# A change to a kernel

A Trainium2 kernel in Tile for eight cores. Each change is traced through the code before it is run; then its result is given, and at the end why.

## The inputs

From the reference program:

~~~python
kernel_name = 'mk_seq_preln_d1_jaxref_r8_d2fe36'
~~~

The reference program's inputs, by name, type and shape, before any split over the cores:

~~~text
L0_attn_x: bfloat16 [32, 256, 128]
L0_attn_norm_weight: bfloat16 [128]
L0_attn_w_qkv: bfloat16 [3072, 128]
L0_attn_w_out: bfloat16 [128, 1024]
L0_attn_persist_mem: bfloat16 [16, 4, 64]
L0_ffn_wf: bfloat16 [128, 128]
L0_ffn_uf: bfloat16 [128, 128]
L0_ffn_bf: bfloat16 [128]
L0_ffn_wi: bfloat16 [128, 128]
L0_ffn_ui: bfloat16 [128, 128]
L0_ffn_bi: bfloat16 [128]
L0_ffn_wc: bfloat16 [128, 128]
L0_ffn_uc: bfloat16 [128, 128]
L0_ffn_bc: bfloat16 [128]
L0_ffn_wo: bfloat16 [128, 128]
L0_ffn_uo: bfloat16 [128, 128]
L0_ffn_bo: bfloat16 [128]
L0_ffn_in_c: bfloat16 [128]
~~~

## The kernel

This version passes the check below. Parts that the changes do not touch are left out, as marked.

~~~python
# ... lines 1 to 7 stand in the diff
F32 = mybir.dt.float32
GROUPS = [list(range(8))]
EPS_LN = 1e-5
EPS_RMS = float(np.finfo(np.float32).eps)
N, DH = 256, 64
NG = 8
def input_shard_spec():
    return {"L0_attn_persist_mem": (("core_a", "core_b", "hbm"), None, None)}
def _rope():
    inv = 1.0 / 10000.0 ** (np.arange(0, DH, 2, dtype=np.float32) / DH)
    fr = np.arange(N, dtype=np.float32)[:, None] * inv[None, :]
    fr = np.repeat(fr, 2, axis=-1)
    sgn = np.where(np.arange(DH) % 2 == 0, -1.0, 1.0)
    cos = np.cos(fr).T
    sin = (np.sin(fr) * sgn).T
    return np.concatenate([np.tile(cos, (2, 2)), np.tile(sin, (2, 2))], 1)
def _consts():
    ident = np.eye(128)
# ... lines 26 to 32 stand in the diff
    kk = np.zeros((128, 2, 32))
    for b in range(4):
        for h in range(2):
            mv[32 * b + 4 * h:32 * b + 4 * h + 4, 2 * b + h] = 1.0
        for j in range(8):
            rep[j, 32 * b + j] = 1.0
    for h in range(2):
        for m in range(4):
            kk[4 * h + m, h, 4 * h + m] = 1.0
    sel = np.zeros((128, 4, 128))
    for g in range(3):
        sel[g, :, 32 * g:32 * g + 32] = 1.0
    one0 = np.zeros((128, 128))
    one0[3, :] = 1.0
# ... lines 47 to 56 stand in the diff
        self.ops, self.banks = [], banks
    def op(self, eng, dur, fn, deps=(), prio=0.0, alloc=(), free=(), lat=0):
# ... lines 59 to 71 stand in the diff
        todo, done = list(self.ops), []
# ... lines 73 to 98 stand in the diff
def kernel(tc, ins, outs):
    nc = tc.nc
    x = ins["L0_attn_x"]
    out = outs[0]
    pid = nc.partition_id()
    rope_d = nc.inline_tensor(_rope().astype(ml_dtypes.bfloat16), name="rope")
    const_np, const2_np = _consts().astype(ml_dtypes.bfloat16), _consts2().astype(ml_dtypes.bfloat16)
    const_d = nc.inline_tensor(const_np, name="consts")
    const2_d = nc.inline_tensor(const2_np, name="consts2")
    class Bank:
        def __init__(self):
            self.first = None
        def mm(self, o, lhsT, rhs, stop=False):
            i = nc.tensor.matmul(o, lhsT=lhsT, rhs=rhs, start=self.first is None, stop=stop, skip_group_check=True)
# ... lines 113 to 119 stand in the diff
        tc.psum_pool(name="big", bufs=6) as pb,
        tc.psum_pool(name="scan", bufs=2) as pscan,
    ):
        B = {}
        T = {}
# ... lines 125 to 130 stand in the diff
        A2 = 1.0 + EPS_RMS
        xl = cp.tile([128, 4, 2, 128], BF, name="xl")
        xlv = x[0:4].rearrange("b (p a) f -> p b a f", a=2)
        cst = cp.tile([128, const_np.shape[1]], BF, name="cst")
        cst2 = cp.tile([128, const2_np.shape[1]], BF, name="cst2")
        nw = cp.tile([128, 1], BF, name="nw")
        nwf = cp.tile([128, 1], F32, name="nwf")
# ... lines 138 to 145 stand in the diff
        fw_names = ["wi", "wf", "wc", "ui", "uf", "uc", "wo", "uo"]
        fraw = cp.tile([128, 8, 128], BF, name="fraw")
        c0 = cp.tile([128, 1], BF, name="c0")
        xres = cp.tile([128, NG, 128], BF, name="xres")
        xrv = x[:, :, :].rearrange("(g t) (r n) f -> r t n g f", t=4, r=8)
        powt = cp.tile([128, 8], F32, name="powt")
        ones_col = cp.tile([128, 1], BF, name="ones_col")
        epst = cp.tile([128, 1], F32, name="epst")
        L = {}
# ... lines 155 to 263 stand in the diff
            bk = Bank()
            pt = take("pm")
            bk.mm(pt[:, 0:64], selrep, pm8[:], stop=True)
            for h in range(2):
                nc.tensor.matmul(pt[64 * h:64 * h + 64, 64:96], lhsT=pm8[:], rhs=selk[:, h], start=False, stop=True, skip_group_check=True, tile_position=(0, 64 * h))
        p1 = op(PE, 200, pm_mm, deps=[L["cst2"], L["pm"]], prio=-40, alloc=["pm"])
        def pm_ev():
            nc.vector.tensor_copy(pmK[:], B["pm"][:, 64:96])
            nc.vector.tensor_tensor(pmV[:], B["pm"][:, 0:64].unsqueeze(1).broadcast_to([128, 8, 64]), mkV.unsqueeze(2).broadcast_to([128, 8, 64]), ALU.mult)
        pm_ok = op(DVE, 700, pm_ev, deps=[p1], prio=-40, free=["pm"])
        woT = cp.tile([128, 8, 128], BF, name="woT")
        def tr8(n, src):
            pt = take(n)[:].bitcast(BF)
            for c in range(8):
                nc.tensor.transpose(pt[:, c * 128:(c + 1) * 128], src[:, c], ident)
        p = op(PE, 500, lambda: tr8("woT", woraw), deps=[L["wo"], L["cst"]], prio=40, alloc=["woT"])
        wo_ok = op(DVE, 600, lambda: nc.vector.tensor_copy(woT[:].rearrange("p c q -> p (c q)"), B["woT"][:].bitcast(BF)), deps=[p], prio=40, free=["woT"])
        fw = cp.tile([128, 3, 128], BF, name="fw")
        fu = cp.tile([128, 2, 3, 128], BF, name="fu")
        fo = cp.tile([128, 2, 128], BF, name="fo")
        bsc = cp.tile([128, 1], F32, name="bsc")
        brT = cp.tile([128, 128], BF, name="brT")
        p = op(PE, 500, lambda: tr8("fr", fraw), deps=[L["fw"], L["cst"]], prio=41, alloc=["fr"])
        def f_ev():
            pt = B["fr"][:].bitcast(BF).rearrange("p (c q) -> p c q", c=8)
            nc.vector.tensor_scalar(fw[:, 0:2], pt[:, 0:2], 0.5, None, ALU.mult)
            nc.vector.tensor_copy(fw[:, 2], pt[:, 2])
            nc.vector.tensor_scalar(fu[:, 0, 0:2], pt[:, 3:5], 0.25, None, ALU.mult)
            nc.vector.tensor_scalar(fu[:, 0, 2], pt[:, 5], 0.5, None, ALU.mult)
            nc.vector.tensor_scalar(fu[:, 1, 0:2], pt[:, 3:5], 0.125, None, ALU.mult)
            nc.vector.tensor_scalar(fu[:, 1, 2], pt[:, 5], 0.25, None, ALU.mult)
            nc.vector.tensor_copy(fo[:, 0], pt[:, 6])
            nc.vector.tensor_scalar(fo[:, 1], pt[:, 7], 0.5, None, ALU.mult)
        f_ok = op(DVE, 1250, f_ev, deps=[p], prio=41, free=["fr"])
        def b_ev():
            nc.vector.memset(bsc[:], 1.0)
            nc.vector.memset(bsc[0:2], 0.5)
            nc.vector.tensor_scalar(brT[:], brow[:], bsc[:, 0:1], None, ALU.mult)
        b_ok = op(DVE, 250, b_ev, deps=[L["fb"], m_init], prio=42)
        send_prev = {"o": gathered[3]}
        H = {}
        def attention(g):
            P = 100.0 * (g + 1)
# ... lines 307 to 315 stand in the diff
                hu = hg[:, u * 512:(u + 1) * 512]
# ... lines 317 to 349 stand in the diff
            for kb in range(2):
                bn = f"v{g}{kb}"
                def vmm(bn=bn, kb=kb):
                    pt = take(bn)
# ... lines 354 to 364 stand in the diff
                t["P1"] = wp.tile([128, 2, 4, 128], BF, name="P1")
            for u in range(3):
                bns = [f"s{g}{u}{hh}" for hh in range(2)]
                def sc(u=u, bns=bns):
                    pts = [take(bn) for bn in bns]
                    bks = [Bank(), Bank()]
                    for hh in range(2):
                        if u < 2:
                            bks[hh].mm(pts[hh][:].rearrange("p (b q) -> p b q", b=2)[:, :, 0:128], ident, maskb.unsqueeze(1).broadcast_to([128, 2, 128]))
                        else:
                            bks[hh].mm(pts[hh][:].rearrange("p (b q) -> p b q", b=4), ident, maskb.unsqueeze(1).broadcast_to([128, 4, 128]))
                    for b in range(2 if u < 2 else 4):
                        for hh in range(2):
                            o = 64 * hh
                            if u < 2:
                                bks[hh].mm(pts[hh][:, b * 256:(b + 1) * 256], t["r", u, 0][o:o + 64, b, 0:128], t["r", u, 1][o:o + 64, b, :], stop=True)
                            else:
                                bks[hh].mm(pts[hh][:, b * 128:(b + 1) * 128], t["r", b // 2, 0][o:o + 64, b % 2, 128:256], t["r", b // 2, 1][o:o + 64, b % 2, 128:256], stop=True)
                mm = op(PE, 550 if u < 2 else 800, sc, deps=[*(rot[u] if u < 2 else rot[0] + rot[1]), H.get(("av", g - 2))], prio=P + 20 + u, alloc=bns)
                H.setdefault(("sc", g), []).append(mm)
# ... lines 385 to 392 left out
            def pmm(bn=bn):
                pt = take(bn)
                for b in range(4):
                    nc.tensor.matmul(pt[32 * b:32 * b + 32, 0:256], lhsT=pmK[:], rhs=t["r", b // 2, 1][:, b % 2, :], start=True, stop=True, tile_position=(0, 32 * b))
            mm = op(PE, 250, pmm, deps=[*rot[0], *rot[1], pm_ok, H.get(("av", g - 2))], prio=P + 23, alloc=[bn])
# ... lines 398 to 405 left out
            for qb in range(2):
                bn = f"o{g}{qb}"
                def av(qb=qb, bn=bn):
# ... lines 409 to 421 left out
                    bpo.mm(po[:], pml, pmV[:].rearrange("p c d -> p (c d)"), stop=True)
                    brs.mm(prs[:, qb * 8:qb * 8 + 8], pml, mkV, stop=True)
                mm = op(PE, 650 if qb == 0 else 900, av, deps=exps[:4] + exps[6:7] + vs[:1] + nrm + [m_init] if qb == 0 else exps + vs + nrm, prio=P + 30 + qb, alloc=[bn, rsb] if qb == 0 else [bn])
                if qb == 0:
                    mm.deps.append((H.get(("tr", g - 2), m_init), 0))
                H["av", g] = mm
                def nr(qb=qb, bn=bn):
                    ri = wp.tile([128, 8], F32, name="ri")
                    nc.vector.reciprocal(ri[:], B[rsb][:, qb * 8:qb * 8 + 8])
                    nc.vector.tensor_tensor(t["O"][:, qb], B[bn][:].rearrange("p (c d) -> p c d", c=8), ri[:].unsqueeze(2).broadcast_to([128, 8, 64]), ALU.mult)
                nrm = [op(DVE, 730, nr, deps=[mm], prio=P + 30 + qb, free=[bn] if qb == 0 else [bn, rsb])]
                t["nrm", qb] = nrm[0]
            bn = f"t{g}"
            evs = []
            for qb in range(2):
                def tr(qb=qb):
                    if qb == 0:
                        take(bn)
                    ptb = B[bn][:].bitcast(BF).rearrange("p (qb b q) -> p qb b q", qb=2, b=4)
                    for b in range(4):
# ... lines 442 to 453 stand in the diff
                CC[g] = (cm, cm.__enter__())
            o_ = op(POOL, 60, opn, deps=[send_prev["o"], *([post_mm[g - 4]] if g >= 4 else [])], prio=-20)
            def snd():
                cc = CC[g][1]
# ... lines 458 to 465 stand in the diff
        post_mm = {}
        def post(g, OTr, arrived):
            P = -10
            bn = f"w{g}"
            t = {}
            def mm():
                pt = take(bn)
                for c in range(8):
                    nc.tensor.matmul(pt[:, 0:128], lhsT=OTr[:, c], rhs=woT[:, c], start=(c == 0), stop=(c == 7))
            o = op(PE, 430, mm, deps=[arrived, wo_ok], prio=P, alloc=[bn])
            post_mm[g] = o
            def a():
                nc.vector.tensor_tensor(x2[:, g], B[bn][:, 0:128], xres[:, g], ALU.add)
                st = wp.tile([128, 6], F32, name="st2")
                t["mv"] = wp.tile([128, 2], F32, name="mv2")
                nc.vector.bn_stats(st[:], x2[:, g])
                nc.vector.bn_aggr(t["mv"][:], st[:])
            o = op(DVE, 600, a, deps=[o, L["xres"]], prio=P, free=[bn])
            def b():
                ve = wp.tile([128, 1], F32, name="ve2")
                nc.gpsimd.tensor_scalar(ve[:], t["mv"][:, 1:2], EPS_LN, None, ALU.add)
                t["rs"] = wp.tile([128, 1], F32, name="rs2")
                nc.gpsimd.tensor_tensor(t["rs"][:], ve[:], powt[:, 0:1], ALU.pow)
            o = op(POOL, 750, b, deps=[o, m_init], prio=P)
            def c():
                t["z"] = wp.tile([128, 128], BF, name="z")
                nc.vector.tensor_scalar(t["z"][:], x2[:, g], t["mv"][:, 0:1], t["rs"][:, 0:1], ALU.subtract, ALU.mult)
            o = op(DVE, 256, c, deps=[o], prio=P)
            bz = f"z{g}"
# ... lines 495 to 500 stand in the diff
            ab = wp.tile([128, 2, 32], BF, name="ab", bufs=3)
            nc.vector.tensor_scalar(ab[:, 0], c0[:, 0:1].broadcast_to([128, 32]), 2.0, None, ALU.mult)
            nc.vector.memset(ab[:, 1], 0.0)
            state["act"], state["ab"] = act, ab
        last = {"ab": op(DVE, 250, scan_init, deps=[L["fb"]], prio=43), "act": None}
        sc_last = {}
        def scan(g, z_ok):
            P = -30
            h = {}
            def pre():
                ps = h["ps"] = pscan.tile([128, 4, 128], F32, name="sc")
                bk = h["bk"] = Bank()
                bk.mm(ps[:].rearrange("p t c -> p (t c)"), brT[:], bsel)
                for k in range(3):
                    bk.mm(ps[:, :, k * 32:(k + 1) * 32], fw[:, k], zT[:, g].rearrange("p (t n) -> p t n", t=4))
            prev = op(PE, 390, pre, deps=[z_ok, f_ok, b_ok, L["cst2"], sc_last.get(g - 2)], prio=P + 1)
            for s in range(4):
                def mm(s=s):
                    for i in range(2):
                        for k in range(3):
                            h["bk"].mm(h["ps"][:, s, k * 32:(k + 1) * 32], fu[:, i, k], state["ab"][:, i], stop=(i == 1))
                m = op(PE, 110, mm, deps=[(last["ab"], 70), prev], prio=P)
                def th(s=s):
                    nc.scalar.activation(state["act"][:, 0:3], h["ps"][:, s, 0:96].rearrange("p (k n) -> p k n", k=3), ACTF.Tanh)
                a = op(ACT, 131, th, deps=[(m, 80), last["act"]], prio=P)
                def v():
                    nab = wp.tile([128, 2, 32], BF, name="ab", bufs=3)
                    act = state["act"]
# ... lines 529 to 568 stand in the diff
~~~

## The check

Each version is built for the chip and then run in the instruction-level simulator with its race detector on. The run must end, and the outputs must be finite and agree with the reference within bounds. A version can fail by a data race, a semaphore race, a deadlock, NaN or inf, wrong values, a read of memory that it has not written, or a refusal by the build. The simulator fills memory that was never written with NaN and refuses most reads of bytes that still belong to an earlier tile. Tile gives a tile its slot at its first write; tiles of one tag take their slots in the order in which the code first writes them, while other ready work may be reordered; a deadlock over slots is found when the kernel is built.

## Change 1, to the kernel above

~~~diff
--- before.py
+++ after.py
@@ -1,7 +1,7 @@
 import numpy as np
 import ml_dtypes
-import concourse.tile as tile
 from concourse import mybir, bass
+from concourse.libnrt import PhysicalAddress, get_dma_mask_from_physical, logical_to_physical_core_id
 ACTF = mybir.ActivationFunctionType
 ALU = mybir.AluOpType
 BF = mybir.dt.bfloat16
@@ -26,7 +26,7 @@
     k = np.arange(128)[:, None]
     q = np.arange(128)[None, :]
     mask = np.where(q >= k, 0.0, -30000.0)
-    return np.concatenate([ident, mask], 1)
+    return np.concatenate([ident, np.eye(128)[np.arange(128) ^ 1], mask], 1)
 def _consts2():
     mv = np.zeros((128, 8))
     rep = np.zeros((128, 128))
@@ -47,10 +47,15 @@
     return np.concatenate([mv, rep, kk.reshape(128, 64), sel.reshape(128, 512), one0], 1)
 class Op:
     def __init__(self, eng, dur, fn, deps, prio, alloc, free, lat):
-        self.eng, self.dur, self.fn, self.prio = eng, dur, fn, prio
+        self.engs = eng if isinstance(eng, dict) else {eng: dur}
+        self.flex = isinstance(eng, dict)
+        self.fn, self.prio = fn, prio
         self.deps = [d if isinstance(d, tuple) else (d, 0) for d in deps if d is not None]
         self.alloc, self.free, self.lat = alloc, free, lat
-        self.start = None
+        self.eng = self.start = self.end = None
+    def trace(self):
+        if self.fn is not None:
+            self.fn(self.eng) if self.flex else self.fn()
 class Plan:
     HOP = 110
     def __init__(self, banks):
@@ -59,13 +64,8 @@
         o = Op(eng, dur, fn, deps, prio, alloc, free, lat)
         self.ops.append(o)
         return o
-    def ready(self, o):
-        t = 0
-        for d, extra in o.deps:
-            if d.start is None:
-                return None
-            t = max(t, d.start + d.dur + d.lat + extra + (self.HOP if d.eng != o.eng else 0))
-        return t
+    def ready(self, o, eng):
+        return max((d.end + d.lat + extra + (self.HOP if d.eng != eng else 0) for d, extra in o.deps), default=0)
     def order(self):
         free_at = {}
         slots = [0] * self.banks
@@ -73,26 +73,28 @@
         while todo:
             best = {}
             for o in todo:
-                r = self.ready(o)
-                if r is None or len(o.alloc) > len(slots):
+                if any(d.start is None for d, _ in o.deps) or len(o.alloc) > len(slots):
                     continue
-                if o.alloc:
-                    r = max(r, sorted(slots)[len(o.alloc) - 1])
-                t = max(r, free_at.get(o.eng, 0))
-                best.setdefault(o.eng, []).append((t, o))
+                bank = sorted(slots)[len(o.alloc) - 1] if o.alloc else 0
+                cand = []
+                for eng, dur in o.engs.items():
+                    t = max(self.ready(o, eng), free_at.get(eng, 0), bank)
+                    cand.append((t + dur, t, eng))
+                _, t, eng = min(cand)
+                best.setdefault(eng, []).append((t, o))
             pick = None
             for eng, c in best.items():
                 t0 = min(t for t, _ in c)
                 t, o = min((c_ for c_ in c if c_[0] <= t0 + 40), key=lambda c_: (c_[1].prio, c_[0]))
                 if pick is None or t < pick[0]:
-                    pick = (t, o)
+                    pick = (t, o, eng)
             assert pick is not None, "no op can run"
-            t, o = pick
-            o.start = t
-            free_at[o.eng] = t + o.dur
+            t, o, eng = pick
+            o.start, o.eng, o.end = t, eng, t + o.engs[eng]
+            free_at[eng] = o.end
             for _ in o.alloc:
                 slots.remove(min(slots))
-            slots += [t + o.dur + self.HOP] * len(o.free)
+            slots += [o.end + self.HOP] * len(o.free)
             todo.remove(o)
             done.append(o)
         return done
@@ -113,7 +115,7 @@
             self.first = self.first or i
             return i
     plan = Plan(6)
-    PE, ACT, DVE, POOL, SP = "PE", "ACT", "DVE", "POOL", "SP"
+    PE, ACT, DVE, POOL, SP, DMAQ = "PE", "ACT", "DVE", "POOL", "SP", "DMAQ"
     with (
         tc.sbuf_pool(name="const", bufs=1) as cp,
         tc.sbuf_pool(name="work", bufs=2) as wp,
@@ -125,6 +127,11 @@
         def take(n):
             B[n] = pb.tile([128, 512], F32, name="bank")
             return B[n]
+        def cpy(eng, o, i):
+            if eng == ACT:
+                nc.scalar.copy(o, i)
+            else:
+                nc.vector.tensor_copy(o, i)
         def dma(o, i, eng=None):
             (eng or nc.sync).dma_start(out=o, in_=i)
         op = plan.op
@@ -138,8 +145,10 @@
         wraw = cp.tile([128, 3, 128], BF, name="wraw")
         wqkv = ins["L0_attn_w_qkv"][:, :].rearrange("(s r p) f -> r p s f", s=3, r=8)
         tab = cp.tile([128, 2, 2, 256], BF, name="tab")
-        xall = cp.tile([128, 4, 2, 128], BF, name="xall")
-        xv = x[:, :, :].rearrange("(j r) (p a) f -> r p j a f", r=8, a=2)
+        xall = cp.tile([128, 3, 2, 128], BF, name="xall")
+        xv = x[4:28].rearrange("(k r) (p a) f -> r p k a f", r=8, a=2)
+        xhalf = cp.tile([128, 128], BF, name="xhalf")
+        xhv = x[28:32].rearrange("b (s p) f -> (b s) p f", s=2)
         pm8 = cp.tile([128, 64], BF, name="pm8")
         woraw = cp.tile([128, 8, 128], BF, name="woraw")
         brow = cp.tile([128, 128], BF, name="brow")
@@ -155,109 +164,128 @@
         m_init = op(POOL, 300, lambda: (
             nc.gpsimd.memset(powt[:], -0.5), nc.gpsimd.memset(ones_col[:], 1.0),
             nc.gpsimd.memset(pm8[:], 0.0), nc.gpsimd.memset(brow[:], 0.0)), prio=-100)
+        warm = cp.tile([128, 512], BF, name="warm")
+        w_init = op(DVE, 150, lambda: nc.vector.memset(warm[:], 0.0), prio=-101)
+        def warm_up():
+            pt = take("warm")
+            for i in range(9):
+                nc.tensor.matmul(pt[:], lhsT=warm[:, 0:128], rhs=warm[:], start=True, stop=True)
+        o = op(PE, 3500, warm_up, deps=[w_init], prio=-101, alloc=["warm"])
+        op(DVE, 10, lambda: nc.vector.tensor_copy(warm[:, 0:1], B["warm"][:, 0:1]), deps=[o], prio=-101, free=["warm"])
         e_init = op(DVE, 30, lambda: nc.vector.memset(epst[:], EPS_LN * EPS_RMS), prio=-100)
-        def load(nm, fn, lat=2100, eng=SP, n=1, deps=()):
-            L[nm] = op(eng, 360 * n, fn, deps=deps, prio=-100 + len(L) * 0.1, lat=lat)
-        load("xl0", lambda: dma(xl[:, 0:2], xlv[:, 0:2]))
-        load("cst", lambda: dma(cst[:], const_d[:, :], nc.scalar), eng=ACT)
-        load("nw", lambda: dma(nw[:], ins["L0_attn_norm_weight"][:].rearrange("(p o) -> p o", o=1), nc.scalar), eng=ACT)
-        load("xl1", lambda: dma(xl[:, 2:4], xlv[:, 2:4], nc.scalar), eng=ACT)
-        load("w", lambda: dma(wraw[:], wqkv[bass.ds(pid, 1)].rearrange("o p s f -> (o p) s f")), lat=2900)
-        load("tab", lambda: dma(tab[:].rearrange("p c b n -> p (c b n)"), rope_d[:, :]), lat=3300)
-        load("xall", lambda: dma(xall[:], xv[bass.ds(pid, 1)].rearrange("o p j a f -> (o p) j a f")), lat=3600)
-        load("cst2", lambda: dma(cst2[:], const2_d[:, :]), lat=3600)
-        load("pm", lambda: dma(pm8[0:8, :], ins["L0_attn_persist_mem"][:, :, :].rearrange("h m d -> (h m) d")), lat=3000, deps=[m_init])
-        load("wo", lambda: dma(woraw[:], ins["L0_attn_w_out"][:, :].rearrange("o (c d) -> o c d", c=8)), lat=3400)
+        def load(nm, fn, size, eng=SP, n=1, deps=()):
+            i = op(eng, 380 * n, fn, deps=deps, prio=-100 + len(L) * 0.1)
+            L[nm] = op(DMAQ, size, None, deps=[(i, 700)], prio=-100 + len(L) * 0.1, lat=900)
+        load("xl0", lambda: dma(xl[:, 0:2], xlv[:, 0:2]), 364)
+        load("cst", lambda: dma(cst[:], const_d[:, :], nc.scalar), 364, eng=ACT)
+        load("nw", lambda: dma(nw[:], ins["L0_attn_norm_weight"][:].rearrange("(p o) -> p o", o=1), nc.scalar), 56, eng=ACT)
+        load("xl1", lambda: dma(xl[:, 2:4], xlv[:, 2:4], nc.scalar), 364, eng=ACT)
+        op(SP, 950, None, prio=-99.85)
+        load("w", lambda: dma(wraw[:], wqkv[bass.ds(pid, 1)].rearrange("o p s f -> (o p) s f")), 546)
+        load("tab", lambda: dma(tab[:].rearrange("p c b n -> p (c b n)"), rope_d[:, :]), 760)
+        load("xall", lambda: dma(xall[:], xv[bass.ds(pid, 1)].rearrange("o p k a f -> (o p) k a f")), 600)
+        load("xhalf", lambda: dma(xhalf[:], xhv[bass.ds(pid, 1)].rearrange("o p f -> (o p) f")), 182)
+        load("cst2", lambda: dma(cst2[:], const2_d[:, :]), 650)
+        load("pm", lambda: dma(pm8[0:8, :], ins["L0_attn_persist_mem"][:, :, :].rearrange("h m d -> (h m) d")), 10, deps=[m_init])
+        load("wo", lambda: dma(woraw[:], ins["L0_attn_w_out"][:, :].rearrange("o (c d) -> o c d", c=8)), 794)
         def ld_f():
             for i, nm in enumerate(fw_names):
                 dma(fraw[:, i], ins["L0_ffn_" + nm][:, :])
-        load("fw", ld_f, n=8)
+        load("fw", ld_f, 1400, n=8)
         def ld_b():
             for nm, k in {"bi": 0, "bf": 1, "bc": 2, "bo": 3}.items():
                 dma(brow[k:k + 1, :], ins["L0_ffn_" + nm][:].rearrange("(o m) -> o m", o=1))
             dma(c0[:], ins["L0_ffn_in_c"][:].rearrange("(p o) -> p o", o=1))
-        load("fb", ld_b, n=5, deps=[m_init])
+        load("fb", ld_b, 100, n=5, deps=[m_init])
         def ld_x():
             for t in range(4):
                 dma(xres[32 * t:32 * t + 32], xrv[bass.ds(pid, 1), t].rearrange("o n g f -> (o n) g f"))
-        load("xres", ld_x, n=4)
+        load("xres", ld_x, 1460, n=4)
         ident = cst[:, 0:128]
-        maskb = cst[:, 128:256]
+        perm = cst[:, 128:256]
+        maskb = cst[:, 256:384]
         mkV = cst2[:, 0:8]
         selrep = cst2[:, 8:136]
         selk = cst2[:, 136:200].rearrange("p (h c) -> p h c", h=2)
         bsel = cst2[:, 200:712]
         one0 = cst2[:, 712:840]
         hl = cp.tile([128, 4, 256], BF, name="hl")
-        hall = [cp.tile([128, 8, 256], BF, name=f"hall{k}") for k in range(4)]
+        hall = [cp.tile([128, 8, 256 if k < 3 else 128], BF, name=f"hall{k}") for k in range(4)]
         CC = {}
         cvt = op(DVE, 70, lambda: nc.vector.tensor_copy(nwf[:], nw[:]), deps=[L["nw"]], prio=-50)
         def open_gather():
             cm = tc.collective(replica_groups=GROUPS, shared_outs=[h[:] for h in hall], sems=4)
             CC["g"] = (cm, cm.__enter__())
         og = op(POOL, 60, open_gather, prio=-90)
-        def ln1(tag, src, k, load_op, dst, prio, sqrt_on_act, after=()):
-            nb = len(k)
-            st = cp.tile([128, nb, 2, 6], F32, name="st" + tag)
-            mv = cp.tile([128, nb, 2, 2], F32, name="mv" + tag)
-            rs = cp.tile([128, nb, 2], F32, name="rs" + tag)
-            h = cp.tile([128, nb, 2, 128], BF, name="h" + tag)
+        def ln1(tag, tiles, dsts, load_op, prio, sqrt_on_act, after=()):
+            n = len(tiles)
+            st = cp.tile([128, n, 6], F32, name="st" + tag)
+            mv = cp.tile([128, n, 2], F32, name="mv" + tag)
+            rs = cp.tile([128, n], F32, name="rs" + tag)
+            h = cp.tile([128, n, 128], BF, name="h" + tag)
             def stats():
-                for j, kk in enumerate(k):
-                    for a in range(2):
-                        nc.vector.bn_stats(st[:, j, a], src[:, kk, a])
-                for j, kk in enumerate(k):
-                    for a in range(2):
-                        nc.vector.bn_aggr(mv[:, j, a], st[:, j, a])
-            s = op(DVE, nb * 2 * 277, stats, deps=[load_op, *after], prio=prio)
+                for j in range(n):
+                    nc.vector.bn_stats(st[:, j], tiles[j])
+                for j in range(n):
+                    nc.vector.bn_aggr(mv[:, j], st[:, j])
+            s = op(DVE, n * 277, stats, deps=[*load_op, *after], prio=prio)
             if sqrt_on_act:
-                q = op(ACT, 250, lambda: nc.scalar.activation(rs[:], mv[:, :, :, 1], ACTF.Sqrt, scale=A2, bias=epst[:, 0:1]), deps=[s, e_init], prio=prio)
-                r = op(DVE, 80, lambda: nc.vector.reciprocal(rs[:].rearrange("p j a -> p (j a)"), rs[:].rearrange("p j a -> p (j a)")), deps=[q], prio=prio)
+                q = op(ACT, 230, lambda: nc.scalar.activation(rs[:], mv[:, :, 1], ACTF.Sqrt, scale=A2, bias=epst[:, 0:1]), deps=[s, e_init], prio=prio)
+                r = op(DVE, 80, lambda: nc.vector.reciprocal(rs[:], rs[:]), deps=[q], prio=prio)
             else:
                 def rsq():
-                    nc.gpsimd.tensor_scalar(rs[:], mv[:, :, :, 1], A2, EPS_LN * EPS_RMS, ALU.mult, ALU.add)
-                    nc.gpsimd.tensor_tensor(rs[:].rearrange("p j a -> p (j a)"), rs[:].rearrange("p j a -> p (j a)"), powt[:, 0:2 * nb], ALU.pow)
-                r = op(POOL, 900, rsq, deps=[s, m_init], prio=prio)
-            hs = []
-            for j, kk in enumerate(k):
-                for a in range(2):
-                    def ap(j=j, kk=kk, a=a, e=nc.vector):
-                        e.tensor_scalar(h[:, j, a], src[:, kk, a], mv[:, j, a, 0:1], rs[:, j, a:a + 1], ALU.subtract, ALU.mult)
-                    if sqrt_on_act and a == 1:
-                        hs.append(op(POOL, 330, lambda ap=ap: ap(e=nc.gpsimd), deps=[r], prio=prio))
+                    nc.gpsimd.tensor_scalar(rs[:], mv[:, :, 1], A2, EPS_LN * EPS_RMS, ALU.mult, ALU.add)
+                    nc.gpsimd.tensor_tensor(rs[:], rs[:], powt[:, 0:n], ALU.pow)
+                r = op(POOL, 820 + 100 * n, rsq, deps=[s, m_init], prio=prio)
+            out_ops = []
+            for d, (dst, j0, nt, ev_prio) in enumerate(dsts):
+                hs = []
+                for j in range(j0, j0 + nt):
+                    def ap(e, j=j):
+                        (nc.vector if e == DVE else nc.gpsimd).tensor_scalar(h[:, j], tiles[j], mv[:, j, 0:1], rs[:, j:j + 1], ALU.subtract, ALU.mult)
+                    hs.append(op({DVE: 225, POOL: 330}, 0, ap, deps=[r], prio=prio))
+                bn = f"ln{tag}{d}"
+                def tr(bn=bn, j0=j0, nt=nt):
+                    pt = take(bn)[:].bitcast(BF)
+                    for j in range(nt):
+                        nc.tensor.transpose(pt[:, j * 128:(j + 1) * 128], h[:, j0 + j], ident)
+                t = op(PE, nt * 60, tr, deps=[*hs, L["cst"]], prio=prio, alloc=[bn])
+                def ev(bn=bn, nt=nt, dst=dst):
+                    pt = B[bn][:].bitcast(BF)[:, 0:nt * 128]
+                    if nt == 1:
+                        nc.scalar.activation(dst, pt, ACTF.Copy, scale=nwf[:, 0:1])
                     else:
-                        hs.append(op(DVE, 225, ap, deps=[r], prio=prio))
-            def tr():
-                pt = take("ln" + tag)[:].bitcast(BF)[:, 0:nb * 256].rearrange("p (j a c) -> p j a c", j=nb, a=2)
-                for j in range(nb):
-                    for a in range(2):
-                        nc.tensor.transpose(pt[:, j, a], h[:, j, a], ident)
-            t = op(PE, nb * 2 * 107, tr, deps=[*hs, L["cst"]], prio=prio, alloc=["ln" + tag])
-            def ev():
-                for j in range(nb):
-                    pt = B["ln" + tag][:].bitcast(BF)[:, j * 256:(j + 1) * 256].rearrange("p (a c) -> p c a", a=2)
-                    nc.scalar.activation(dst[:, j].rearrange("p (c a) -> p c a", a=2), pt, ACTF.Copy, scale=nwf[:, 0:1])
-            return op(ACT, nb * 265, ev, deps=[t, cvt], prio=prio, free=["ln" + tag])
-        hl_ready = [ln1("l0", xl, (0, 1), L["xl0"], hl[:, 0:2], -60, True),
-                    ln1("l1", xl, (2, 3), L["xl1"], hl[:, 2:4], -59, True)]
+                        pt = pt.rearrange("p (b a c) -> p b a c", a=2, c=128)
+                        for b in range(nt // 2):
+                            nc.scalar.activation(dst[:, b], pt[:, b].rearrange("p a c -> p c a"), ACTF.Copy, scale=nwf[:, 0:1])
+                out_ops.append(op(ACT, nt * 133, ev, deps=[t, cvt], prio=ev_prio, free=[bn]))
+            return out_ops
+        def four(v):
+            return v.rearrange("p b (c a) -> p b c a", a=2)
+        hl_ready = ln1("l0", [xl[:, b, a] for b in (0, 1) for a in range(2)], [(four(hl[:, 0:2]), 0, 4, -60)], [L["xl0"]], -60, True)
+        hl_ready += ln1("l1", [xl[:, b, a] for b in (2, 3) for a in range(2)], [(four(hl[:, 2:4]), 0, 4, -59)], [L["xl1"]], -59, True)
+        hTs = [cp.tile([128, 1, 256], BF, name=f"hT{k}") for k in range(3)] + [cp.tile([128, 128], BF, name="hT3")]
+        done = ln1("k0", [xall[:, 0, a] for a in range(2)], [(four(hTs[0]), 0, 2, -58)], [L["xall"]], -58, False)
+        done += ln1("k1", [xall[:, k, a] for k in (1, 2) for a in range(2)] + [xhalf[:]],
+                    [(four(hTs[1]), 0, 2, 110), (four(hTs[2]), 2, 2, 160), (hTs[3][:], 4, 1, 170)], [L["xall"], L["xhalf"]], 105, False, after=[done[0]])
         gathered = []
-        hTs = [cp.tile([128, 1, 256], BF, name=f"hT{k}") for k in range(4)]
         for k in range(4):
-            r = ln1(f"k{k}", xall, (k,), L["xall"], hTs[k], -58 + k, False, after=[hl_ready[1]] if k == 0 else [])
             def send(k=k):
                 cc = CC["g"][1]
-                inc = cc.remote_dma_broadcast_einops(hall[k][:], hTs[k][:, 0], remote_sem=cc.sems[k], repeat="R p f -> S p R f")
+                inc = cc.remote_dma_broadcast_einops(hall[k][:], hTs[k][:, 0] if k < 3 else hTs[3][:], remote_sem=cc.sems[k], repeat="R p f -> S p R f")
                 cc.wait_inc(cc.sems[k], inc, acquire=[hall[k][:]])
                 if k == 3:
                     CC["g"][0].__exit__(None, None, None)
-            gathered.append(op(POOL, 150, send, deps=[r, (og, 2500)], prio=-58 + k, lat=3600))
-        wT = cp.tile([128, 3, 128], BF, name="wT")
+            P = (-58, 115, 165, 175)[k]
+            o = op(POOL, 150, send, deps=[done[k], (og, 2500), *gathered[-1:]], prio=P)
+            gathered.append(op(DMAQ, 1456 if k < 3 else 728, None, deps=[(o, 300)], prio=P, lat=1300))
+        wT = cp.tile([128, 5, 128], BF, name="wT")
         def w_tr():
             pt = take("wT")[:].bitcast(BF)
-            for i, s in enumerate((1, 0, 2)):
-                nc.tensor.transpose(pt[:, i * 128:(i + 1) * 128], wraw[:, s], ident)
+            for i, (s, m) in enumerate(((1, ident), (0, ident), (2, ident), (1, perm), (0, perm))):
+                nc.tensor.transpose(pt[:, i * 128:(i + 1) * 128], wraw[:, s], m)
         wt = op(PE, 330, w_tr, deps=[L["w"], L["cst"]], prio=-57, alloc=["wT"])
-        w_ok = op(ACT, 370, lambda: nc.scalar.copy(wT[:].rearrange("p c q -> p (c q)"), B["wT"][:].bitcast(BF)[:, 0:384]), deps=[wt], prio=-57, free=["wT"])
+        w_ok = op(ACT, 580, lambda: nc.scalar.copy(wT[:].rearrange("p c q -> p (c q)"), B["wT"][:].bitcast(BF)[:, 0:640]), deps=[wt], prio=-57, free=["wT"])
         pmK = cp.tile([128, 32], BF, name="pmK")
         pmV = cp.tile([128, 8, 64], BF, name="pmV")
         def pm_mm():
@@ -307,9 +335,12 @@
             if g == 0:
                 hg = hl[:].rearrange("p b n -> p (b n)")
                 src = hl_ready
+            elif g < 7:
+                hg = hall[(g - 1) // 2][:, 4 * ((g - 1) % 2):4 * ((g - 1) % 2) + 4, :].rearrange("p b n -> p (b n)")
+                src = [gathered[(g - 1) // 2]] * 2
             else:
-                hg = hall[g // 2][:, 4 * (g % 2):4 * (g % 2) + 4, :].rearrange("p b n -> p (b n)")
-                src = [gathered[g // 2]] * 2
+                hg = hall[3][:].rearrange("p b n -> p (b n)")
+                src = [gathered[3]] * 2
             t = {}
             rot = []
             for u in range(2):
@@ -317,33 +348,37 @@
                 def new_qk(u=u):
                     t["qk", u] = wp.tile([128, 2, 2, 512], BF, name="qk", bufs=3)
                 es = []
-                for i in range(2):
+                for i in range(2 if g else 4):
                     bn = f"p{g}{u}{i}"
-                    mm = op(PE, 213, lambda bn=bn, i=i, hu=hu: nc.tensor.matmul(take(bn)[:], lhsT=wT[:, i], rhs=hu, start=True, stop=True),
-                            deps=[src[u], w_ok, *H.get(("mul", 2 * g + u - 3), [])], prio=P + u, alloc=[bn])
-                    def ev(bn=bn, i=i, u=u, new=new_qk):
+                    mm = op(PE, 213, lambda bn=bn, i=i, hu=hu: nc.tensor.matmul(take(bn)[:], lhsT=wT[:, i if i < 2 else i + 1], rhs=hu, start=True, stop=True),
+                            deps=[src[u], w_ok, *H.get(("mul", 2 * g + u - 3), [])], prio=P + u + i * 0.01, alloc=[bn])
+                    def ev(e, bn=bn, i=i, u=u, new=new_qk):
                         if i == 0:
                             new()
-                        nc.scalar.copy(t["qk", u][:, 0, i], B[bn][:])
-                    es.append(op(ACT, 478, ev, deps=[mm, *es], prio=P + u, free=[bn]))
+                        cpy(e, t["qk", u][:, i // 2, i % 2], B[bn][:])
+                    es.append(op({ACT: 478, DVE: 598}, 0, ev, deps=[mm, *es[:1]], prio=P + u, free=[bn]))
                 def swap(u=u):
                     v = t["qk", u][:].rearrange("(p two) s i n -> two p s (i n)", two=2)
                     dma(v[0, :, 1], v[1, :, 0])
                     dma(v[1, :, 1], v[0, :, 0])
-                sw = op(SP, 720, swap, deps=es, prio=P + u, lat=2300)
+                if g:
+                    sw = op(SP, 760, swap, deps=es, prio=P + u)
+                    sw = [op(DMAQ, 728, None, deps=[(sw, 500)], prio=P + u, lat=900)]
+                else:
+                    sw = es
                 sums = []
                 for i in range(2):
                     def mul(u=u, i=i):
                         m = wp.tile([128, 2, 512], BF, name=f"m{i}", bufs=3)
                         t["m", u, i] = m
                         nc.vector.tensor_tensor(m[:], t["qk", u][:, :, i], tab[:].rearrange("p c b n -> p c (b n)"), ALU.mult)
-                    ml = op(DVE, 602, mul, deps=[sw, L["tab"], H.get(("add", 2 * g + u - 3, i))], prio=P + 10 + u)
+                    ml = op(DVE, 602, mul, deps=[*sw, L["tab"], H.get(("add", 2 * g + u - 3, i))], prio=P + 10 + u)
                     H.setdefault(("mul", 2 * g + u), []).append(ml)
-                    def add(u=u, i=i):
+                    def add(e, u=u, i=i):
                         r = wp.tile([128, 2, 256], BF, name=f"r{i}", bufs=4)
                         t["r", u, i] = r
-                        nc.gpsimd.tensor_tensor(r[:].rearrange("p b n -> p (b n)"), t["m", u, i][:, 0], t["m", u, i][:, 1], ALU.add)
-                    sums.append(op(POOL, 1105, add, deps=[ml, *H.get(("sc", g - 2), [])], prio=P + 12 + u))
+                        (nc.vector if e == DVE else nc.gpsimd).tensor_tensor(r[:].rearrange("p b n -> p (b n)"), t["m", u, i][:, 0], t["m", u, i][:, 1], ALU.add)
+                    sums.append(op({POOL: 1105, DVE: 335}, 0, add, deps=[ml, *H.get(("sc", g - 2), [])], prio=P + 12 + u))
                     H["add", 2 * g + u, i] = sums[-1]
                 rot.append(sums)
             vs = []
@@ -354,11 +389,11 @@
                     for b in range(4):
                         nc.tensor.matmul(pt[:, b * 128:(b + 1) * 128], lhsT=hg[:, b * 256 + kb * 128:b * 256 + kb * 128 + 128], rhs=wT[:, 2], start=True, stop=True)
                 mm = op(PE, 213, vmm, deps=[*src, w_ok, H.get(("av", g - 2))], prio=P + 5, alloc=[bn])
-                def vev(bn=bn, kb=kb):
+                def vev(e, bn=bn, kb=kb):
                     if kb == 0:
                         t["V"] = wp.tile([128, 2, 4, 128], BF, name="V")
-                    nc.scalar.copy(t["V"][:, kb].rearrange("p b d -> p (b d)"), B[bn][:])
-                vs.append(op(ACT, 478, vev, deps=[mm, *vs], prio=P + 18, free=[bn]))
+                    cpy(e, t["V"][:, kb].rearrange("p b d -> p (b d)"), B[bn][:])
+                vs.append(op({ACT: 478, DVE: 598}, 0, vev, deps=[mm, *vs], prio=P + 18, free=[bn]))
             exps = []
             def new_p():
                 t["P0"] = wp.tile([128, 2, 2, 2, 256], BF, name="P0")
@@ -442,12 +477,12 @@
                         nc.tensor.transpose(ptb[:, qb, b], t["O"][:, qb, 2 * b:2 * b + 2].rearrange("p c d -> p (c d)"), ident)
                 mm = op(PE, 230, tr, deps=[t["nrm", qb]] + evs, prio=P + 33 + qb, alloc=[bn] if qb == 0 else [])
                 H["tr", g] = mm
-                def tev(qb=qb):
+                def tev(e, qb=qb):
                     if qb == 0:
                         t["OTs"] = wp.tile([128, 8, 4, 32], BF, name="OTs")
                     ptb = B[bn][:].bitcast(BF).rearrange("p (qb b q) -> p qb b q", qb=2, b=4)
-                    nc.vector.tensor_copy(t["OTs"][:, 4 * qb:4 * qb + 4], ptb[:, qb].rearrange("p b (s n) -> p s b n", s=4))
-                evs.append(op(DVE, 335, tev, deps=[mm, H.get(("snd", g - 2))], prio=P + 33 + qb, free=[bn] if qb else []))
+                    cpy(e, t["OTs"][:, 4 * qb:4 * qb + 4], ptb[:, qb].rearrange("p b (s n) -> p s b n", s=4))
+                evs.append(op({DVE: 335, ACT: 478}, 0, tev, deps=[mm, H.get(("snd", g - 2))], prio=P + 33 + qb, free=[bn] if qb else []))
             OTr = cp.tile([128, 8, 128], BF, name=f"OTr{g % 4}")
             def opn():
                 cm = tc.collective(replica_groups=GROUPS, shared_outs=[OTr[:]], sems=1)
@@ -458,8 +493,8 @@
                 inc = cc.remote_dma_broadcast_einops(OTr[:], t["OTs"][:].rearrange("p s b n -> p s (b n)"), remote_sem=cc.sems[0], rearrange="R p S f -> S p R f")
                 cc.wait_inc(cc.sems[0], inc, acquire=[OTr[:]])
                 CC[g][0].__exit__(None, None, None)
-            send_prev["o"] = op(POOL, 150, snd, deps=[*evs, (o_, 2200)], prio=-20, lat=3300)
-            H["snd", g] = send_prev["o"]
+            o = H["snd", g] = op(POOL, 150, snd, deps=[*evs, (o_, 2200)], prio=-20)
+            send_prev["o"] = op(DMAQ, 728, None, deps=[(o, 700)], prio=-20, lat=1000)
             return OTr, send_prev["o"]
         zT = cp.tile([128, NG, 128], BF, name="zT")
         x2 = cp.tile([128, NG, 128], F32, name="x2")
@@ -495,6 +530,7 @@
             o = op(PE, 60, lambda: nc.tensor.transpose(take(bz)[:].bitcast(BF)[:, 0:128], t["z"][:], ident), deps=[o], prio=P, alloc=[bz])
             return op(DVE, 131, lambda: nc.vector.tensor_copy(zT[:, g], B[bz][:].bitcast(BF)[:, 0:128]), deps=[o], prio=P, free=[bz])
         state = {}
+        cfx = cp.tile([128, 4, 32], BF, name="cfx")
         def scan_init():
             act = wp.tile([128, 4, 32], BF, name="act", bufs=3)
             nc.vector.tensor_scalar(act[:, 3], c0[:, 0:1].broadcast_to([128, 32]), 2.0, None, ALU.mult)
@@ -529,40 +565,68 @@
                     nc.vector.scalar_tensor_tensor(nab[:], act[:, 0:2], 1.0, act[:, 2:4], ALU.add, ALU.mult)
                     state["ab"] = nab
                 last["ab"] = op(DVE, 135, v, deps=[(a, 70)], prio=P)
-                def w():
+                def w(fin=(g == NG - 1 and s == 3)):
                     nab = state["ab"]
+                    if fin:
+                        nc.vector.scalar_tensor_tensor(cfx[:], nab[:, 1:2].broadcast_to([128, 4, 32]), 0.5, nab[:, 0:1].broadcast_to([128, 4, 32]), ALU.mult, ALU.add)
+                        return
                     nact = wp.tile([128, 4, 32], BF, name="act", bufs=3)
                     nc.vector.scalar_tensor_tensor(nact[:, 3], nab[:, 1], 0.5, nab[:, 0], ALU.mult, ALU.add)
                     state["act"] = nact
                 last["act"] = op(DVE, 102, w, deps=[(last["ab"], 40)], prio=P)
                 sc_last[g] = a
+        z_ok = []
         for g in range(NG):
             r_, arr = attention(g)
-            scan(g, post(g, r_, arr))
+            z_ok.append(post(g, r_, arr))
+            scan(g, z_ok[g])
+        gd = nc.dram_tensor("gathered_out", [32, 256, 128], BF)
+        gv = gd[:, :, :].rearrange("(c g t) (r n) f -> c r t n g f", c=4, g=2, r=8)
+        fin = [cp.tile([128, 2, 128], BF, name=f"fin{c}") for c in range(4)]
+        fbk = [Bank(), Bank()]
+        def f_pre(i):
+            pt = take(f"f{i}")
+            fbk[i].mm(pt[:].rearrange("p (g f) -> p g f", g=4), one0, brT[:].unsqueeze(1).broadcast_to([128, 4, 128]))
+        def f_z(g):
+            fbk[g // 4].mm(B[f"f{g // 4}"][:, (g % 4) * 128:(g % 4 + 1) * 128], zT[:, g], fo[:, 0])
+        pre = []
+        for i in range(2):
+            pre.append(op(PE, 213, lambda i=i: f_pre(i), deps=[H["av", NG - 1], f_ok, b_ok, *pre], prio=900, alloc=[f"f{i}"]))
+        zs = [op(PE, 60, lambda g=g: f_z(g), deps=[pre[g // 4], z_ok[g], f_ok], prio=900) for g in range(NG)]
+        def open_out():
+            cm = tc.collective(replica_groups=GROUPS, shared_outs=[gd[:, :, :]], sems=4)
+            CC["o"] = (cm, cm.__enter__())
+        oo = op(POOL, 60, open_out, deps=[send_prev["o"]], prio=-20)
+        fin_ops = []
+        for i in range(2):
+            m = op(PE, 213, lambda i=i: fbk[i].mm(B[f"f{i}"][:].rearrange("p (g f) -> p g f", g=4), cfx[:].rearrange("p t n -> p (t n)"),
+                                                  fo[:, 1:2].broadcast_to([128, 4, 128]), stop=True),
+                   deps=[(last["act"], 70), *zs[4 * i:4 * i + 4]], prio=0)
+            for c in (2 * i, 2 * i + 1):
+                ths = {}
+                def th(c=c, ths=ths):
+                    ths["t"] = wp.tile([128, 256], BF, name="th", bufs=4)
+                    nc.scalar.activation(ths["t"][:], B[f"f{c // 2}"][:, (c % 2) * 256:(c % 2 + 1) * 256], ACTF.Tanh)
+                a = op(ACT, 264, th, deps=[m], prio=c, free=[f"f{i}"] if c % 2 else [])
+                def add(c=c, ths=ths):
+                    nc.vector.tensor_tensor(fin[c][:].rearrange("p g f -> p (g f)"), ths["t"][:], x2[:, 2 * c:2 * c + 2].rearrange("p g f -> p (g f)"), ALU.add)
+                fin_ops.append(op(DVE, 330, add, deps=[a], prio=c))
+        def gather_out():
+            cc = CC["o"][1]
+            for arm in tc.SwitchCoreId([mybir.EngineType.Pool, mybir.EngineType.SP]):
+                rank = arm.logical % 8
+                root = PhysicalAddress.from_phys(logical_to_physical_core_id(arm.logical - rank, arm.node_id_4 & 1, trn_type="TRN2"))
+                mask = get_dma_mask_from_physical(arm.pa.phys, root.phys)
+                for c in range(4):
+                    cc.remote_dma(gv[c, rank], fin[c][:], remote_sem=cc.sems[c], pid=root.pnc, routing_id=root.rid, dma_engine_mask=mask)
+                if rank == 0:
+                    senders = [PhysicalAddress.from_phys(logical_to_physical_core_id(arm.logical + r, arm.node_id_4 & 1, trn_type="TRN2")) for r in range(8)]
+                    inc = sum(bin(get_dma_mask_from_physical(s.phys, root.phys)).count("1") for s in senders)
+                    for c in range(4):
+                        cc.wait_inc(cc.sems[c], inc, acquire=[gd[8 * c:8 * c + 8]])
+                        nc.sync.dma_start(out=out[8 * c:8 * c + 8], in_=gd[8 * c:8 * c + 8])
+            CC["o"][0].__exit__(None, None, None)
+        go = op(POOL, 150, gather_out, deps=[*fin_ops, oo], prio=0)
         with tc.manual_schedule():
             for o in plan.order():
-                o.fn()
-            cf = state["act"][:, 3]
-            cfx = cp.tile([128, 4, 32], BF, name="cfx")
-            nc.vector.tensor_copy(cfx[:], cf.unsqueeze(1).broadcast_to([128, 4, 32]))
-            ov = out[:, :, :].rearrange("(c g t) (s n) f -> c t n s g f", c=4, g=2, s=8)
-            for c in range(4):
-                pt = take(f"f{c}")
-                bk = Bank()
-                for i in range(2):
-                    o_ = pt[:, i * 128:(i + 1) * 128]
-                    bk.mm(o_, one0, brT[:])
-                    bk.mm(o_, zT[:, 2 * c + i], fo[:, 0])
-                for i in range(2):
-                    bk.mm(pt[:, i * 128:(i + 1) * 128], cfx[:].rearrange("p t n -> p (t n)"), fo[:, 1], stop=True)
-                th = wp.tile([128, 256], BF, name="th")
-                nc.scalar.activation(th[:], pt[:, 0:256], ACTF.Tanh)
-                fin = cp.tile([128, 256], BF, name=f"fin{c}")
-                nc.vector.tensor_tensor(fin[:], th[:], x2[:, 2 * c:2 * c + 2].rearrange("p g f -> p (g f)"), ALU.add)
-                ev = cp.tile([128, 8, 2, 128], BF, name=f"ev{c}")
-                with tc.collective(replica_groups=GROUPS, shared_outs=[ev[:]], sems=1) as cc:
-                    inc = cc.remote_dma_broadcast_einops(ev[:].rearrange("p s g f -> p s (g f)"), fin[:], remote_sem=cc.sems[0], repeat="R p f -> S p R f")
-                    cc.wait_inc(cc.sems[0], inc, acquire=[ev[:]])
-                for t in range(4):
-                    for g in range(2):
-                        (nc.sync if t % 2 else nc.scalar).dma_start(out=ov[c, t, :, :, g], in_=ev[32 * t:32 * t + 32, :, g])
+                o.trace()
~~~

### Trace

1. Hunks in order.
   - Imports: `PhysicalAddress` and two core-id helpers.
   - `_consts` gains a 128-column permutation, so `maskb` moves to 256:384.
   - `Op`/`Plan`: engine dicts, `end`, a `DMAQ` pseudo-engine and `trace()`.
   - `cpy` is added. `xall` shrinks to 3 tiles; `xhalf` is new.
   - `warm_up` is new, using one "bank" slot. Loads are remodelled.
   - `ln1` is rewritten; `hall[3]` becomes `[128,8,128]`. The sends are chained.
   - `wT` grows from 3 to 5 blocks. For g = 0 the swap DMA is replaced by two more projections.
   - The engines of several evacuations are left to the plan.
   - `cfx` is computed in the last scan step. The tail becomes ops f0/f1, `fin`, and a gather of rows to rank 0 through DRAM `gd`.

2. Does the planner trace in a legal order? `order()` skips an op while any dependency has `start is None`, so every dependency is traced before its user. `ready` reads `d.end`, set at the pick. An op with `fn` None is skipped by `trace`, but its own dependencies still hold, so a user of `L["w"]` follows the DMA op. A freed slot enters `slots` only after the freeing op is picked, so each `take` of a freed slot follows the trace of a freeing reader. This closes.

3. Do engine dicts reach functions with the right signature? `ap(e, j=j)`, `ev(e, ...)`, `add(e, ...)`, `vev(e, ...)` and `tev(e, ...)` take the engine, and their ops all pass dicts. The rest pass strings and take no engine. The POOL choices, `ap` and `add`, touch only SBUF (`h`, `tiles`, `m`, `r`), which respects the Trainium skill's rule that GpSimd has no PSUM access. Reads of banks go only to ACT or DVE.

4. Warm-up: `memset(warm)` precedes nine matmuls of 128x512 into one bank, 2048 bytes, each `start=True`. The DVE copy reads column 0 and lets the slot go. All bytes read are written.

5. First normalisation. `l0` has n = 4, with tiles (b,a) = (0,0),(0,1),(1,0),(1,1). Transposes fill 512 bf16 columns, `ev` splits them "(b a c)" with b = 2, and `dst[:, b]` is `[128, c, a]` against `p c a`. Column n = 2c+a matches `(p a)` of the load. `k1` has n = 5; `powt[:, 0:5]` fits 8 columns. Its dsts start at j = 0, 2, 4 with counts 2, 2, 1, so `xhalf` goes to `hTs[3]` untouched by the interleave.

6. Do batches line up? `xv` takes `x[4:28]` as "(k r)", batch 4+8k+r. For g = 1, `hall[0][:, 0:4]` is batches 4..7; g = 4 uses `hall[1][:, 4:8]`, batches 16..19; g = 6 uses `hall[2][:, 4:8]`, batches 24..27. For g = 7, `hall[3]` flattens 8x128 = 1024 columns. Rank r = 2b+s holds half s of batch 28+b, so column b*256+s*128+p is right.

7. `four(hTs[0])` passes a tile, not `hTs[0][:]`, to `rearrange`. Apart from `four(hTs[1])` and `four(hTs[2])`, a slice is taken first elsewhere in the printed code. Whether a tile itself carries `rearrange` is not decided by a printed line. This stays open as a build risk.

8. Sends. Each depends on `gathered[-1:]`, so send 0 < 1 < 2 < 3, and the exit at k = 3 is last. `send_prev` starts as `gathered[3]`, so `opn` for g = 0 comes after that exit; collectives do not nest. Later sends have prio 115 and up, but g = 1 needs only `gathered[0]`, and nothing that send 1 needs depends on g = 1. No cycle appears, and all cores trace one order.

9. g = 0 without the swap. `wT` blocks are (1), (0), (2), (1 perm), (0 perm). The permuted transpose gives out = in.T @ perm, column n holding row n^1. Projections i = 0..3 use blocks 0, 1, 3, 4 and write `qk[:, 0,0]`, `[0,1]`, `[1,0]`, `[1,1]`. Slot 1 is therefore the pair-swapped copy the DMA used to make. V still uses block 2. Five transposes fill 640 of 1024 bf16 columns, and the copy takes 0:640. `sw = es` lists all four evacuations and `es[:1]` makes the tile first. The Trainium skill describes the transpose as a matmul against the second operand, which a permutation fits.

10. `cfx`: at g = 7, s = 3 `nab[:, 1:2]` and `nab[:, 0:1]` broadcast to `[128,4,32]`; the product by 0.5 plus the other is what `act[:, 3]` held. `state["act"]` is not read after it, and the final matmul depends on `last["act"]`.

11. f0/f1. `f_pre` writes all 512 columns with the only `start`, since `Bank.first` is None. The Trainium skill says a first matmul clears the bits of the whole bank, and nothing else starts in it. Four `f_z` add 128 columns each, then the final matmul adds `cfx` times a broadcast `fo[:, 1:2]` over 512. Both banks are taken after `H["av", 7]`, leaving four of six for t, w and z, each needing one at a time. Two tanh reads per bank follow. `th` has bufs=4 for 4 tiles.

12. Gather. `gv[c, rank]` covers batches 8c..8c+7 and rows 32*rank..+31; eight ranks and four c fill `gd`. Root waits on `sems[c]`, one semaphore per chunk, for the sum of mask popcounts over eight senders, with `acquire=[gd[8 * c:8 * c + 8]]` before the DMA to `out`. Per-chunk semaphores avoid the shared-semaphore trap of the Trainium skill's DMA page. `open_out` follows the last attention send, and `gather_out` follows all four `fin` writes.

13. Is the `remote_dma` operand accepted? The destination is `[4,32,2,128]` and the source `[128,2,128]`: equal element counts, 32768, in equal order, but different ranks. The printed lines do not show whether the builder matches counts or shapes. Another open point: only rank 0 writes `out`, while the old tail wrote it on every core; the check's reading of other cores is not printed.

14. Space: the four `ev` tiles of 4096 bytes per partition go, `fin` adds 4x512, `th` and `warm` a little. No growth of weight.

15. Weighing. Data flow, indices, bank use and ordering close by steps 2 to 12. No certain fault was found. Open are the mismatched ranks and the bare tile in `four` (a build refusal) and the root-only output. The riskiest new access is root's read of `gd`, closed by `cc.wait_inc(cc.sems[c], inc, acquire=[gd[8 * c:8 * c + 8]])`. A pass is the forecast, with refusal next.

Verdict before the run: it passes the check (chance of passing: 66 in 100).

### Result

The version passed the check.

## Why change 1 passed

A near version produced NaN or inf:

~~~text
concourse.bass_interp.WorkerFailure: Worker process crashed during simulation: 1 (exit code 1), 2 (exit code 1), 4 (exit code 1), 5 (exit code 1), 6 (exit code 1), 7 (exit code 1), 8 (exit code 1)
Worker 1 raised bass_rust.NonfiniteError: gathered_out has 262144 nan elements, 100%
(The other workers' errors are in this exception's `raised`, and on stderr.)
~~~

From that version to this one:

~~~diff
--- before.py
+++ after.py
@@ -614,5 +614,5 @@
         def gather_out():
             cc = CC["o"][1]
-            for arm in tc.SwitchCoreId([mybir.EngineType.Pool]):
+            for arm in tc.SwitchCoreId([mybir.EngineType.Pool, mybir.EngineType.SP]):
                 rank = arm.logical % 8
                 root = PhysicalAddress.from_phys(logical_to_physical_core_id(arm.logical - rank, arm.node_id_4 & 1, trn_type="TRN2"))
@@ -620,4 +620,10 @@
                 for c in range(4):
                     cc.remote_dma(gv[c, rank], fin[c][:], remote_sem=cc.sems[c], pid=root.pnc, routing_id=root.rid, dma_engine_mask=mask)
+                if rank == 0:
+                    senders = [PhysicalAddress.from_phys(logical_to_physical_core_id(arm.logical + r, arm.node_id_4 & 1, trn_type="TRN2")) for r in range(8)]
+                    inc = sum(bin(get_dma_mask_from_physical(s.phys, root.phys)).count("1") for s in senders)
+                    for c in range(4):
+                        cc.wait_inc(cc.sems[c], inc, acquire=[gd[8 * c:8 * c + 8]])
+                        nc.sync.dma_start(out=out[8 * c:8 * c + 8], in_=gd[8 * c:8 * c + 8])
             CC["o"][0].__exit__(None, None, None)
         go = op(POOL, 150, gather_out, deps=[*fin_ops, oo], prio=0)
@@ -625,4 +631,2 @@
             for o in plan.order():
                 o.trace()
-            for c in range(4):
-                nc.sync.dma_start(out=out[8 * c:8 * c + 8], in_=gd[8 * c:8 * c + 8])
~~~

The easiest place to break is the read of `gd` after the push. `cc.remote_dma(gv[c, rank], fin[c][:], ..., pid=root.pnc, ...)` sends every rank's slice to the root's `gd`, so no printed line writes `gd` on the other seven cores, and the root's own copy fills only as pushes land.

Two things in the `if rank == 0` block keep this right. The copy to `out` sits inside that arm, so only the core whose `gd` is filled reads it. Before it stands `cc.wait_inc(cc.sems[c], inc, acquire=[gd[8 * c:8 * c + 8]])`. The call itself executes nothing and holds no engine: it declares the count the semaphore will gain, and this core's later reads and writes of the buffer in `acquire=` wait for it. So the root's `nc.sync` read of the chunk waits for the count summed over eight senders.

The near version had neither: each core ran `nc.sync.dma_start(out=out[8 * c:8 * c + 8], in_=gd[8 * c:8 * c + 8])` after the plan, with no announced count. Its message, "gathered_out has 262144 nan elements, 100%", is exactly one chunk, 8 x 256 x 128, read with nothing in it. The check's rule that unwritten memory holds NaN explains the value. The message does not map workers to ranks; an unwaited root could also read too early. `mybir.EngineType.SP` joins the switch as the arm now issues a `nc.sync` DMA.

On a chip. No chip run of this version is shown, and a pass in the simulator leaves that open.

The trace in hindsight. Step 12 decided it, with step 15 naming root's read of `gd` and the `wait_inc` that orders it. The trace did not say that `gd` on the other cores is never filled; step 13 treated the root-only output as a doubt, when it is half of the protection.

Step 14 is false in "`fin` adds 4x512": the removed tail already held four `fin` tiles of 256 bf16 columns, 512 bytes each, so they add nothing. Its conclusion on space stands.

The pass settles three open doubts for this check: the unequal ranks of `gv[c, rank]` and `fin[c][:]`, the bare tile given to `four`, and `out` written on rank 0 alone. Step 13's last doubt rested on checker behaviour that is not printed.

To carry over. When an all-core gather becomes a push to one root, check that the pushed buffer is read only on the root and behind an announced count covering every sender, with that buffer in `acquire=`.
